# A change to a kernel

A Trainium2 kernel in raw Bass. Each change is traced through the code before it is run; then its result is given, and at the end why.

## The inputs

The reference program's inputs, by name, type and shape:

~~~text
x: float32 [16, 256, 256]
ctx_1024: float32 [16, 120, 256]
mask_BxS2_bk1: bool [16, 120]
L0_attn_ln1_g: float32 [256]
L0_attn_ln1_b: float32 [256]
L0_attn_ln2_g: float32 [256]
L0_attn_ln2_b: float32 [256]
L0_attn_time_decay: float32 [256]
L0_attn_time_first: float32 [256]
L0_attn_tmk: float32 [1, 1, 256]
L0_attn_tmv: float32 [1, 1, 256]
L0_attn_tmr: float32 [1, 1, 256]
L0_attn_Wk: float32 [256, 256]
L0_attn_Wv: float32 [256, 256]
L0_attn_Wr: float32 [256, 256]
L0_attn_Wo: float32 [256, 256]
L0_attn_f_tmk: float32 [1, 1, 256]
L0_attn_f_tmr: float32 [1, 1, 256]
L0_attn_fWk: float32 [1024, 256]
L0_attn_fWr: float32 [256, 256]
L0_attn_fWv: float32 [256, 1024]
L0_xattn_Wq: float32 [256, 256]
L0_xattn_Wk: float32 [256, 256]
L0_xattn_Wv: float32 [256, 256]
L0_xattn_Wo: float32 [256, 256]
L0_ffn_W_in: float32 [256, 1024]
L0_ffn_b_in: float32 [1024]
L0_ffn_W_out: float32 [1024, 256]
L0_ffn_b_out: float32 [256]
~~~

## The kernel

This version passes the check below. Parts that the changes do not touch are left out, as marked.

~~~python
from contextlib import ExitStack
import concourse.bass as bass
from concourse import mybir
ALU = mybir.AluOpType
ACT = mybir.ActivationFunctionType
AX = mybir.AxisListType
F32 = mybir.dt.float32
BF16 = mybir.dt.bfloat16
F32R = mybir.dt.float32r
I32 = mybir.dt.int32
P = 128
B, T, C = 16, 256, 256
S2 = 120
H, HD = 16, 16
HID = 1024
N = B * T
NT = N // P
# ... lines 18 to 20 left out
G = B // GB
CC = C // P
HC = HID // P
# ... lines 24 to 28 left out
def wait(eng, sem, g, per=1, k=0, back=0):
# ... lines 30 to 49 left out
class Memory:
    def __init__(self, nc, stack, whole=None, side="left"):
        self.nc, self.stack, self.whole, self.side = nc, stack, whole or stack, side
    def sb(self, name, shape, dt=F32):
        return self.stack.enter_context(self.nc.sbuf_tensor(name, list(shape), dt, side=self.side))
    def ps(self, name, shape=(P, 512), dt=F32):
        return self.stack.enter_context(self.nc.psum_tensor(name, list(shape), dt))
    def sem(self, name):
        return self.whole.enter_context(self.nc.semaphore(name))
# ... lines 59 to 74 left out
def refine(chain, dve, rstd, t, v):
    chain.link(dve.tensor_tensor(t, rstd, rstd, ALU.mult))
    chain.link(dve.tensor_tensor(t, t, v, ALU.mult))
    chain.link(dve.tensor_scalar(t, t, -0.5, 1.5, ALU.mult, ALU.add))
    chain.link(dve.tensor_tensor(rstd, rstd, t, ALU.mult))
def variance(chain, dve, stats, msum, var, vpe, t):
    chain.link(dve.tensor_tensor(msum, stats[:, :, 1], stats[:, :, 4], ALU.add))
    chain.link(dve.tensor_tensor(t, stats[:, :, 1], stats[:, :, 4], ALU.subtract))
    chain.link(dve.tensor_tensor(var, stats[:, :, 2], stats[:, :, 5], ALU.add))
    chain.link(dve.scalar_tensor_tensor(t, t, 0.25, t, ALU.mult, ALU.mult))
    chain.link(dve.scalar_tensor_tensor(var, var, 1.0 / C, t, ALU.mult, ALU.add))
    chain.link(dve.tensor_scalar(vpe, var, EPS, None, ALU.add))
# ... lines 87 to 99 left out
ROWS = HD * len(TERMS)
MASK_ROW = ROWS
MASKED = 1e30
LOADS = 4
STORES = 2
PIECES = 4
# ... lines 106 to 108 left out
def prepare_pass(nc, shared, dram):
    with ExitStack() as stack:
        m = Memory(nc, stack, shared["whole"])
# ... lines 112 to 115 left out
        ctx = m.sb("s_ctx", [S2, B, C])
# ... lines 117 to 119 left out
        values = m.sb("s_values", [S2, B, C])
# ... lines 121 to 125 left out
        mask_in = m.sb("s_mask_in", [B, S2], mybir.dt.uint8)
        mask_add = m.sb("s_mask_add", [B, S2], BF16)
        ps_c, ps_k, ps_v = ([m.ps(f"s_ps_{n}{i}") for i in range(2)] for n in "ckv")
        s = {n: m.sem("s_" + n) for n in """par_in w_in mask_in mask_add ident ctx_tr ctx_t k k1
            k_rest k2 k3 v v_out stored stats w_raw_in w_o1_in others w_hi w_lo exp_decay decay rows rows_set""".split()}
# ... lines 131 to 141 left out
        with nc.Block() as block:
            @block.sync
            def _(sp):
                x_tiles = dram["x"].rearrange("(n p) c -> p n c", p=P)
                contexts = dram["ctx"].rearrange("b s c -> s b c")
                def load_context(n):
                    some = slice(n * B // STORES, (n + 1) * B // STORES)
                    sp.dma_start(ctx[:, some, :], contexts[:, some, :]).then_inc(ctx_in[n], 16)
                def load_x(n):
                    some = slice(n * NT // LOADS, (n + 1) * NT // LOADS)
                    sp.dma_start(xs[:, some, :], x_tiles[:, some, :]).then_inc(x_in[n], 16)
# ... lines 153 to 167 left out
                for n in range(PIECES):
                    seqs = slice(n * B // PIECES, (n + 1) * B // PIECES)
                    done = (n + 1) * G // PIECES
                    sp.wait_ge(s["v_out"], done)
                    sp.dma_start(dram["values"][:, seqs, :], values[:, seqs, :]).then_inc(s["stored"], 16)
                    for part, ready in enumerate(("k1", "k2", "k3")):
                        sp.wait_ge(s[ready], done)
# ... lines 175 to 179 left out
            def _(pool):
# ... lines 181 to 184 left out
                pool.memset(decay_row[:], 0.0).then_inc(s["rows"], 1)
                pool.wait_ge(s["decay"], 1)
                pool.wait_ge(s["rows"], 1)
                for c in range(CC):
                    two = slice(c * GB, (c + 1) * GB)
                    pool.tensor_scalar(decay_row[:, two, :], decay_row[:, two, :], decay[:, c:c + 1], None, ALU.add).then_inc(s["rows"], 1)
                pool.wait_ge(s["rows"], 1 + CC)
                pool.memset(decay_row[:, :, 0:1], NEG_HUGE).then_inc(s["rows_set"], 1)
                for product in range(PRODUCED):
                    for c in range(CC):
                        for n, (parts, factor) in enumerate(((w_now, par[:, TMK + product, c:c + 1]), (w_before, others[:, product, c:c + 1]))):
                            pool.wait_ge(s["w_hi"], (product * CC + c) * 2 + n + 1)
                            pool.tensor_scalar(scaled[:], w_raw[:, product, c, :], factor, None, ALU.mult).then_inc(s["rows_set"], 1)
                            pool.wait_ge(s["rows_set"], (product * CC + c) * 2 + n + 2)
                            pool.tensor_tensor(parts[1][:, product, c, :], scaled[:], parts[0][:, product, c, :].bitcast(F32),
                                               ALU.subtract).then_inc(s["w_lo"], 1)
                            pool.wait_ge(s["w_lo"], (product * CC + c) * 2 + n + 1)
            @block.scalar
            def _(act):
                act.wait_ge(s["par_in"], 16)
                act.activation(rise[:], par[:, DECAY, :], ACT.Exp).then_inc(s["exp_decay"], 1)
                def high_parts(product):
                    if product == 0:
                        act.wait_ge(s["w_raw_in"], 16 * PRODUCED)
                        act.wait_ge(s["others"], 1)
                    for c in range(CC):
                        for parts, factor in ((w_now, par[:, TMK + product, c:c + 1]), (w_before, others[:, product, c:c + 1])):
                            act.activation(parts[0][:, product, c, :], w_raw[:, product, c, :], ACT.Copy, scale=factor).then_inc(s["w_hi"], 1)
# ... lines 213 to 216 left out
                def step(g, i):
# ... lines 218 to 222 left out
                    act.activation(values[:, bass.ds(g * GB, GB), :], ps_v[i][0:S2, :].rearrange("s (b c) -> s b c", b=GB),
# ... lines 224 to 235 left out
            def _(dve):
                dve.wait_ge(s["mask_in"], 16)
                dve.tensor_scalar(mask_add[:], mask_in[:], -1.0, MASKED, ALU.add, ALU.mult).then_inc(s["mask_add"], 1)
                dve.wait_ge(s["par_in"], 16)
                dve.tensor_scalar(others[:], par[:, TMK:TMK + PRODUCED, :], -1.0, 1.0, ALU.mult, ALU.add).then_inc(s["others"], 1)
# ... lines 241 to 246 left out
                def step(g, i):
                    wait(dve, s["k1"], g)
                    wait(dve, s["k3"], g, back=2)
                    dve.tensor_tensor(by_sequence(k_rest[i][:]), by_sequence(chunks(ps_k[i])), keys(0, g), ALU.subtract).then_inc(s["k_rest"], 1)
# ... lines 251 to 254 left out
                    dve.tensor_tensor(keys(2, g), by_sequence(k_rest[i][:]), keys(1, g), ALU.subtract).then_inc(s["k3"], 1)
                def factors():
# ... lines 257 to 264 left out
                    chain.link(dve.tensor_scalar(vpe_y, var_y, EPS, None, ALU.add))
# ... lines 266 to 346 left out
FACTOR_STEPS = 14
def factors(pool, stats, small, part, factor, root):
    a, z = FACTORS_OF[part % 2]
    msum, var, vpe, t, rstd, shift = (small[:, i, a:z] for i in (0, 1, 2, 3, 7, 8))
    done = part * FACTOR_STEPS
    def link(ins):
        nonlocal done
        done += 1
        ins.then_inc(factor, 1)
        pool.wait_ge(factor, done)
    link(pool.tensor_tensor(msum, stats[:, a:z, 1], stats[:, a:z, 4], ALU.add))
    link(pool.tensor_tensor(t, stats[:, a:z, 1], stats[:, a:z, 4], ALU.subtract))
    link(pool.tensor_tensor(var, stats[:, a:z, 2], stats[:, a:z, 5], ALU.add))
# ... lines 360 to 362 left out
    link(pool.tensor_tensor(var, var, t, ALU.add))
    link(pool.tensor_scalar(vpe, var, EPS, None, ALU.add))
# ... lines 365 to 367 left out
    link(pool.tensor_scalar(t, t, -0.5, 1.5, ALU.mult, ALU.add))
# ... lines 369 to 371 left out
def inverse_root(act, small, part, factor, root):
# ... lines 373 to 376 left out
    act.activation(small[:, 7, a:z], small[:, 4, a:z], ACT.Exp, scale=-0.5).then_inc(root, 1)
def mixes_pass(nc, shared, dram):
    with ExitStack() as stack:
        m = Memory(nc, stack, shared["whole"])
# ... lines 381 to 400 left out
        def whole(buf):
# ... lines 402 to 425 left out
        with nc.Block() as block:
            @block.sync
            def _(sp):
# ... lines 429 to 434 left out
                for raw, name in zip(shared["p_raw"], ("W_in_t", "W_out")):
                    sp.dma_start(raw[:], dram[name].rearrange("(h p) c -> p h c", p=P)).then_inc(cs["next_in"], 16)
# ... lines 437 to 440 left out
            def _(pool):
# ... lines 442 to 450 left out
                def low_weights(n, raw, parts):
                    pool.wait_ge(cs["w_hi"], n)
                    pool.tensor_tensor(parts[1][:], raw, parts[0][:].bitcast(F32), ALU.subtract).then_inc(cs["w_lo"], 1)
                def difference(g):
                    for c in range(CC):
                        wait(pool, cs["xn"], g, CC, c)
                        wait(pool, cs["mixed"], g, 2 * CC, 2 * CC - 1, back=1)
                        pool.tensor_tensor(pair(diff, c), c_xn[:, c, :, 1:T + 1], c_xn[:, c, :, 0:T], ALU.subtract).then_inc(cs["diff"], 1)
                def step(g):
                    for half in range(2):
                        pool.tensor_tensor(two(xs, g, half), two(xs, g, half), two(x1s, g, half), ALU.add).then_inc(cs["sum"], 1)
# ... lines 462 to 480 left out
            def _(act):
                def skipped(n):
                    act.activation(x1s[:, n:n + 1, :], xs[:, n:n + 1, :], ACT.Identity, bias=shift[:, n:n + 1],
                                   scale=rstd[:, n:n + 1]).then_inc(s["y"], 1)
                def normalised(g, j):
# ... lines 486 to 488 left out
                    act.activation(yhat[:, j:j + 1, :], xs[:, n:n + 1, :], ACT.Identity, bias=shift_y[:, n:n + 1],
                                   scale=rstd_y[:, n:n + 1]).then_inc(s["yhat"], 1)
# ... lines 491 to 494 left out
                def affine(g, i):
                    for c in range(CC):
                        wait(act, s["transposed"], g, CC, c)
                        wait(act, s["lo"], g, back=1)
                        act.activation(xn[:, c], ps_t[:, c, :].rearrange("p (b t) -> p b t", b=GB), ACT.Identity,
                                       bias=par[:, LN1_B, c:c + 1], scale=par[:, LN1_G, c:c + 1]).then_inc(s["xn"], 1)
# ... lines 501 to 503 left out
                def step(g, i):
# ... lines 505 to 510 left out
                    for c in range(CC):
                        two = slice(c * GB, (c + 1) * GB)
                        act.activation(at(e_new)[:, two, :], delta[:, two, :], ACT.Relu, bias=decay[:, c:c + 1],
                                       scale=-1.0).then_inc(s["new"], 1)
                    wait(act, s["new"], g, CC + 1, CC - 1)
                    act.activation(at(e_new), at(e_new), ACT.Exp, scale=-1.0).then_inc(s["new"], 1)
                    for c in range(CC):
                        two = slice(c * GB, (c + 1) * GB)
                        act.activation(at(e_old)[:, two, :], delta[:, two, :], ACT.Relu, bias=rise[:, c:c + 1]).then_inc(s["arg_old"], 1)
                    wait(act, s["arg_old"], g, CC, CC - 1)
                    act.activation(at(e_old), at(e_old), ACT.Exp, scale=-1.0).then_inc(s["old"], 1)
# ... lines 522 to 535 left out
                    act.activation(gate[:], gate[:], ACT.Exp, bias=GATE_LOG, scale=-1.0).then_inc(s["gate"], 1)
# ... lines 537 to 541 left out
                    act.activation(den[:], den[:], ACT.Exp, scale=-1.0).then_inc(s["rden"], 1)
                def root(part):
                    inverse_root(act, p_small if part == 2 else small, part, cs["factor"], cs["root"])
                def high_weights(raw, parts, came):
                    act.wait_ge(cs[came], 16)
                    act.activation(parts[0][:], raw, ACT.Copy).then_inc(cs["w_hi"], 1)
                def channel_normalise(g):
                    for j in range(GT):
# ... lines 550 to 552 left out
                        act.activation(yhat[:, j:j + 1, :], x1s[:, one, :], ACT.Identity, bias=c_shift[:, one],
                                       scale=c_rstd[:, one]).then_inc(cs["xhat"], 1)
                def project_normalise():
                    for j in range(GT):
                        if j == 0:
                            wait(act, cs["transposed"], G - 1, CC, CC - 1)
                        act.activation(yhat[:, j:j + 1, :], xs[:, j:j + 1, :], ACT.Identity, bias=p_small[:, 8, j:j + 1],
                                       scale=p_small[:, 7, j:j + 1]).then_inc(cs["xhat"], 1)
                def channel_affine(g):
                    for c in range(CC):
                        wait(act, cs["transposed"], g, CC, c)
                        wait(act, cs["mixed"], g, 2 * CC, 2 * CC - 1, back=1)
                        act.activation(c_xn[:, c, :, 1:T + 1], bank(ps_t, c), ACT.Identity, bias=col(LN2_B, c),
                                       scale=col(LN2_G, c)).then_inc(cs["xn"], 1)
# ... lines 567 to 572 left out
                def channel_step(g):
# ... lines 574 to 588 left out
                    for half in range(2):
                        wait(act, cs["r"], g, 2, half)
                        wait(act, cs["x"], g, 2, half, back=1)
                        act.activation(gated[:, half, :], ps_r[:, half, :], ACT.Tanh, scale=0.5).then_inc(cs["th"], 1)
# ... lines 593 to 624 left out
            def _(dve):
                def low_part(g, i):
                    wait(dve, s["hi"], g)
                    wait(dve, s["r"], g, CC, CC - 1, back=2)
                    dve.tensor_tensor(x_lo[i][:, :, :, 1:T + 1], xn[:], x_hi[i][:, :, :, 1:T + 1].bitcast(F32),
                                      ALU.subtract).then_inc(s["lo"], 1)
                def exponents(g):
                    wait(dve, s["k"], g, CC, CC - 1)
                    dve.tensor_tensor_scan(whole(top), whole(decay_row), ps_k[:].rearrange("p c t -> p (c t)"), NEG_HUGE,
                                           ALU.add, ALU.max).then_inc(s["top"], 1)
                    wait(dve, s["top"], g)
                    wait(dve, s["arg_old"], g, CC, CC - 1, back=1)
                    dve.tensor_tensor(later(delta), sequences(ps_k)[:, :, 1:T], top[:, :, 0:T - 1], ALU.subtract).then_inc(s["delta"], 1)
                    wait(dve, s["delta"], g)
                    for c in range(CC):
                        two = slice(c * GB, (c + 1) * GB)
                        dve.tensor_scalar(later(ratio)[:, two, :], later(delta)[:, two, :], par[:, FIRST, c:c + 1], LOG_RATIO,
                                          ALU.add, ALU.min).then_inc(s["limit"], 1)
# ... lines 643 to 651 left out
                def denominator(g):
                    wait(dve, s["old"], g)
                    dve.tensor_tensor_scan(whole(den_s), whole(e_old), whole(e_new), 0.0, ALU.mult, ALU.add).then_inc(s["den_s"], 1)
                def sums(g):
                    wait(dve, s["ratio"], g)
                    wait(dve, s["den_s"], g)
                    dve.tensor_tensor(den[:], before(den_s), ratio[:], ALU.add).then_inc(s["den_a"], 1)
                    wait(dve, s["ev"], g)
                    dve.tensor_tensor_scan(whole(num_s), whole(e_old), whole(ev), 0.0, ALU.mult, ALU.add).then_inc(s["num_s"], 1)
# ... lines 661 to 663 left out
                    dve.scalar_tensor_tensor(den[:], gate[:], 1.0, den[:], ALU.add, ALU.mult).then_inc(s["den"], 1)
                    wait(dve, s["rv"], g)
                    wait(dve, s["num_s"], g)
                    dve.tensor_tensor(num[:], num[:], before(num_s), ALU.add).then_inc(s["num"], 1)
                def residual(g):
# ... lines 669 to 671 left out
                    dve.tensor_tensor(x1s[:, four, :], x1s[:, four, :], ps_t[:].rearrange("p k (o c) -> p (k o) c", o=2),
                                      ALU.add).then_inc(s["x1"], 1)
# ... lines 674 to 692 left out
                def mix(g, buf, factor):
                    for c in range(CC):
                        wait(dve, cs["diff"], g, CC, c)
                        dve.scalar_tensor_tensor(pair(buf, c), pair(diff, c), col(factor, c), c_xn[:, c, :, 0:T],
                                                 ALU.mult, ALU.add).then_inc(cs["mixed"], 1)
                def low_mixed(g):
                    for c in range(CC):
                        wait(dve, cs["k_hi"], g, CC, c)
                        wait_mixed_key(dve, g, c)
                        dve.tensor_tensor(k_parts[1][:, c, :], xk[:, c, :], k_parts[0][:, c, :].bitcast(F32),
                                          ALU.subtract).then_inc(cs["k_lo"], 1)
                def mix_both(g):
                    for c in range(CC):
# ... lines 706 to 709 left out
                        for buf, factor in ((xk, F_TMK), (xr, F_TMR)):
                            dve.scalar_tensor_tensor(pair(buf, c), pair(diff, c), col(factor, c), c_xn[:, c, :, 0:T],
                                                     ALU.mult, ALU.add).then_inc(cs["mixed"], 1)
                def finish(g):
                    for half in range(2):
                        wait(dve, cs["out"], g, 2, half)
                        wait(dve, cs["th"], g, 2, half)
                        dve.scalar_tensor_tensor(gated[:, half, :], gated[:, half, :], 1.0, ps_v[:, half, :],
                                                 ALU.add, ALU.mult).then_inc(cs["gated"], 1)
                    for half in range(2):
                        wait(dve, cs["gated"], g, 2, half)
                        wait(dve, cs["sum"], g, 2, half)
                        dve.scalar_tensor_tensor(two(xs, g, half), halves(gated[:, half, :]), 0.5, two(xs, g, half),
                                                 ALU.mult, ALU.add).then_inc(cs["x"], 1)
# ... lines 724 to 727 left out
                def channel_step(g):
                    if within(g - 1):
                        finish(g - 1)
                    for k in range(HC + 1):
# ... lines 732 to 734 left out
                        if k > 0:
                            wait(dve, cs["hi"], g, HC, k - 1)
                            wait(dve, cs["square"], g, HC, k - 1)
                            dve.tensor_tensor(squares[1][:, k - 1, :], square[:, (k - 1) % 4, :],
                                              squares[0][:, k - 1, :].bitcast(F32), ALU.subtract).then_inc(cs["lo"], 1)
# ... lines 740 to 753 left out
            def _(pe):
# ... lines 755 to 762 left out
                def project(i, product, bank, done):
                    for co in range(CC):
                        terms = [(w[part_w][:, product, k, co * P:(co + 1) * P], x[i][:, k, :, at:at + T])
# ... lines 766 to 769 left out
                        last.then_inc(s[done], 1)
# ... lines 771 to 774 left out
                def values(g, i):
# ... lines 776 to 793 left out
                def step(g, i):
                    values(g, i)
# ... lines 796 to 829 left out
                def by_token(g, products, ps, done, chunks):
                    for j in range(GT):
# ... lines 832 to 834 left out
                                                 weight[:, k, :], start=(n == 0 and k == 0),
                                                 stop=(n == len(products) - 1 and k == chunks - 1))
                        if j % 2:
                            last.then_inc(cs[done], 1)
                def channel_step(g):
                    hidden_units(g)
                    wait(pe, cs["mixed"], g, 2 * CC, 2 * CC - 1)
                    wait(pe, cs["th"], g, 2, 1, back=1)
                    if first_of_channel(g):
                        wait(pe, s["arg_gate"], G - 1)
                        pe.wait_ge(cs["wr_in"], 16)
                    by_token(g, [(xr, w_r)], ps_r, "r", CC)
                    channel_transposes(g + 1)
                    if first_of_channel(g):
                        pe.wait_ge(cs["w_lo"], 2)
                        wait(pe, s["rv"], G - 1)
                    wait(pe, cs["lo"], g, HC, HC - 1)
                    wait(pe, cs["gated"], g, 2, 1, back=1)
                    by_token(g, [(squares[x_part], w_v[w_part]) for w_part, x_part in PRODUCTS], ps_v, "out", HC)
                transposes(0)
                pe.wait_ge(s["zeros"], 4)
                keys(0, 0)
                transposes(1)
                pairs(pe, step, G, first=3, last=3)
                wait(pe, s["delta"], G - 1)
                pe.wait_ge(cs["w_lo"], 1)
                groups(pe, channel_step, 1)
MAGIC = 1.5 * 2.0 ** 23
X_LEVELS, W_LEVELS = 32767.0, 127.0
LOADED = 16 * (2 * PARTS + 1)
# ... lines 865 to 870 stand in the diff
    first = 0
    for part in range(PARTS):
        copies = PARTS - part
        rows = slice(first * HD, (first + copies) * HD)
        sp.dma_start(q_pack[rows, :, :], dram["q_parts"][part, b].rearrange("(d o h) t -> d o (h t)", o=1, d=HD)
                     .to_broadcast([HD, copies, H * T])).then_inc(came, 16)
        sp.dma_start(k_pack[rows, :, :], dram["k_parts"][0:copies, b].rearrange("r (d h) s -> d r (h s)", d=HD)).then_inc(came, 16)
        first += copies
    sp.dma_start(k_pack[MASK_ROW:MASK_ROW + 1, :, :], dram["mask_add"][bass.ds(b, 1), :]
                 .rearrange("b (o s) -> b o s", o=1).to_broadcast([1, H, S2])).then_inc(came, 16)
def diagonal(v_block):
    flat = v_block[:].rearrange("s h w -> s (h w)")
    return bass.AP(flat.tensor, flat.offset, [list(flat.ap[0]), [4 * HD, H // 2], [3 * HD, 2], [1, HD]])
def project_pass(nc, shared, dram):
    with ExitStack() as stack:
        m = Memory(nc, stack, shared["whole"])
        chain, start = shared["chain"], shared["chain"].n
        xs, ident, stats, values = (shared[n] for n in ("xs", "ident", "stats", "values"))
        q_pack, k_pack, v_block, w_o = (shared[n] for n in ("q_pack", "k_pack", "v_block", "w_o"))
        ident_b, ones_block, top_parts = (shared[n] for n in ("ident_b", "ones_block", "top_parts"))
        w_in, w_out, in_back, out_back = (shared[n] for n in ("w_in", "w_out", "in_back", "out_back"))
        w_q, raw, ints, x_t, q_parts, q_rest, xhat = (shared["p_" + n] for n in "wq raw ints x_t q_parts q_rest xhat".split())
        largest = m.sb("p_largest", [P, HC])
        scale = [m.sb(f"p_scale{i}", [P, HC]) for i in range(2)]
        small = shared["p_small"]
        rstd, shift = small[:, 7, :], small[:, 8, :]
        ps_t = [m.ps(f"p_ps_t{c}") for c in range(CC)]
        ps_q = [[m.ps(f"p_ps_q{i}{c}") for c in range(CC)] for i in range(2)]
        ps_w = [m.ps(f"p_ps_w{c}", [P, HID], BF16) for c in range(CC)]
        s = {n: m.sem("p_" + n) for n in """xhat transposed x_t0 x_t1 q q1 q_rest q2 q3
            out0 out1 ones const ident scaled product ints turned attention_in rows_in""".split()}
        shared["q_stored"] = [s["out0"], s["out1"]]
        def sequences(buf):
            return buf.rearrange("p (b t) -> p b t", b=GB)
        with nc.Block() as block:
            @block.sync
            def _(sp):
                def step(g, i):
                    for part, q_done in enumerate(("q1", "q2", "q3")):
                        wait(sp, s[q_done], g, CC, CC - 1)
                        sp.dma_start(dram["q_parts"][part, g * GB:(g + 1) * GB].rearrange("b (c p) t -> p (b c) t", p=P),
                                     q_parts[i][:, part].rearrange("p b c t -> p (b c) t")).then_inc(s[f"out{i}"], 16)
                sp.dma_start(values[:, 0:VALUES_BEFORE, :], dram["values"][:, 0:VALUES_BEFORE, :]).then_inc(s["attention_in"], 16)
                sp.dma_start(w_o[:], dram["xWo"].rearrange("(k p) n -> p k n", p=P)).then_inc(s["attention_in"], 16)
                for g in range(G):
# ... lines 916 to 929 stand in the diff
            def wait_stored(eng, g, i):
                if not isinstance(g, int) or g >= 2:
                    eng.wait_ge(s[f"out{i}"], (g - i) * (16 * PARTS // 2))
# ... lines 933 to 943 stand in the diff
                for i in range(2):
                    pool.memset(v_block[i][:], 0.0).then_inc(s["const"], 1)
                pool.wait_ge(s["const"], 5)
                pool.affine_select(out=ident_b[:], in_=ident_b[:], compare_op=ALU.not_equal, fill=1.0, base=0,
                                   pattern=[[-1, P]], channel_multiplier=1).then_inc(s["ident"], 1)
                for e in range(2):
# ... lines 950 to 959 stand in the diff
                    for j in range(GT):
                        one = bass.ds(g * GT + j, 1)
                        if j == 0:
                            wait(act, s["transposed"], g, CC, CC - 1, back=2)
                        act.activation(xhat[:, j:j + 1, :], xs[:, one, :], ACT.Identity, bias=shift[:, one],
                                       scale=rstd[:, one]).then_inc(s["xhat"], 1)
                def first_chunk(g, i):
                    wait(act, s["transposed"], g, CC, 0, back=1)
                    wait(act, s["q"], g, CC, CC - 1, back=2)
                    act.activation(x_t[i][:, 0, :], ps_t[0][:], ACT.Copy).then_inc(s["x_t0"], 1)
                def step(g, i):
                    if within(g + 1):
                        first_chunk(g + 1, 1 - i)
                    if within(g + 2):
                        if isinstance(g, int) and g == 2:
                            act.wait_ge(shared["factor"], 4 * FACTOR_STEPS)
                        normalise(g + 2)
                    wait_stored(act, g, i)
                    for c in range(CC):
                        wait(act, s["q"], g, CC, c)
                        act.activation(q_parts[i][:, 0, :, c, :], sequences(ps_q[i][c][:]), ACT.Copy).then_inc(s["q1"], 1)
                    for c in range(CC):
                        wait(act, s["q_rest"], g, CC, c)
                        act.activation(q_parts[i][:, 1, :, c, :], sequences(q_rest[:, c]), ACT.Copy).then_inc(s["q2"], 1)
                normalise(1)
                inverse_root(act, small, 3, shared["factor"], shared["root"])
                pairs(act, step, G, first=3, last=3)
            @block.vector
            def _(dve):
                chain.on(dve)
                def scales(i, back):
                    chain.link(dve.tensor_reduce(largest[:], raw[i][:], AX.X, ALU.max, apply_absolute_value=True))
                    chain.link(dve.tensor_scalar(largest[:], largest[:], 1e-8, None, ALU.max))
                    chain.link(dve.tensor_scalar(back[:], largest[:], 1.0 / W_LEVELS, None, ALU.mult))
                    chain.link(dve.reciprocal(scale[i][:], largest[:]))
                    dve.tensor_scalar(scale[i][:], scale[i][:], W_LEVELS, None, ALU.mult).then_inc(s["scaled"], 1)
# ... lines 996 to 999 left out
                def step(g, i):
                    if within(g + 1):
                        second_chunk(g + 1, 1 - i)
                    for c in range(CC):
                        wait(dve, s["q1"], g, CC, c)
                        wait(dve, s["q3"], g, CC, c, back=1)
                        dve.tensor_tensor(sequences(q_rest[:, c]), sequences(ps_q[i][c][:]), q_parts[i][:, 0, :, c, :], ALU.subtract).then_inc(s["q_rest"], 1)
                    wait_stored(dve, g, i)
                    for c in range(CC):
                        wait(dve, s["q2"], g, CC, c)
                        wait(dve, s["q_rest"], g, CC, c)
                        dve.tensor_tensor(q_parts[i][:, 2, :, c, :], sequences(q_rest[:, c]), q_parts[i][:, 1, :, c, :], ALU.subtract).then_inc(s["q3"], 1)
                for g in range(3):
                    step(g, g % 2)
                    if g < 2:
                        scales(g, (in_back, out_back)[g])
                with dve.Fori(2, G // 2) as pair:
                    step(pair * 2 - 1, 1)
                    step(pair * 2, 0)
                step(G - 1, 1)
                for c in range(CC):
                    dve.wait_ge(s["turned"], c + 1)
                    dve.tensor_copy(w_in[:, c, :], ps_w[c][:])
            @block.tensor
            def _(pe):
                def transposes(g):
                    for c in range(CC):
                        wait(pe, s[f"x_t{c}"], g, back=2)
                        for j in range(GT):
                            if c == 0:
                                wait(pe, s["xhat"], g, GT, j, back=1)
                            last = pe.transpose(ps_t[c][:, j * P:(j + 1) * P], xhat[:, j, c * P:(c + 1) * P], ident[:])
                        last.then_inc(s["transposed"], 1)
                def step(g, i):
                    if within(g + 1) and not (isinstance(g, int) and g == 0):
                        transposes(g + 1)
                    for c in range(CC):
                        wait(pe, s[f"x_t{c}"], g, back=1)
                    for co in range(CC):
                        wait(pe, s["q_rest"], g, CC, co, back=2)
                        for k in range(CC):
                            last = pe.matmul(ps_q[i][co][:], w_q[:, k, co * P:(co + 1) * P], x_t[i][:, k, :],
                                             start=(k == 0), stop=(k == CC - 1))
                        last.then_inc(s["q"], 1)
                    if isinstance(g, int) and g == 0:
# ... lines 1045 to 1051 stand in the diff
                    last.then_inc(s["turned"], 1)
PAIRS = H // 2
OCTETS = 2
QUADS = H // 4
TILES = T // P
SCORES = TILES * QUADS
SLOTS = 2 * HD
def heads_of_pair(p):
    octet, q = p // 4, p % 4
    return [8 * octet + 4 * (q % 2) + q // 2 + 2 * j for j in range(2)]
def attention_pass(nc, shared, dram):
    with ExitStack() as stack:
        m = Memory(nc, stack, shared["whole"])
        xs, stats, values, x_max, x_min = (shared[n] for n in ("xs", "stats", "values", "x_max", "x_min"))
        q_pack, k_pack, v_block, w_o = (shared[n] for n in ("q_pack", "k_pack", "v_block", "w_o"))
        ident_b, ones_block, top_parts = (shared[n] for n in ("ident_b", "ones_block", "top_parts"))
        top = m.sb("a_top", [P, TILES, H])
        top_rest = m.sb("a_top_rest", [P, TILES, H])
        top_t = m.sb("a_top_t", [PARTS * H, T], BF16)
        probs = m.sb("a_probs", [S2, PAIRS, 2 * T])
        rsum = m.sb("a_rsum", [P, OCTETS, T])
        heads = [m.sb(f"a_heads{i}", [P, OCTETS, T]) for i in range(2)]
        ps_s, ps_p = ([m.ps(f"a_ps_{n}{i}") for i in range(2)] for n in "sp")
        ps_a = [m.ps(f"a_ps_a{o}", [P, 2, T]) for o in range(OCTETS)]
        ps_m, ps_top = m.ps("a_ps_m", [P, TILES, C]), m.ps("a_ps_top")
        top_bank = ps_top[:].bitcast(BF16)
        s = {n: m.sem("a_" + n) for n in """values_in top_in v_block
            scores top top_split top_tr top_t logits probs sums ln rsum heads wo x""".split()}
        rows_in = [m.sem(f"a_rows_in{i}") for i in range(SLOTTED)]
        def part_of_top(part):
            return top_parts[:, :, part * H:(part + 1) * H]
        with nc.Block() as block:
            @block.sync
            def _(sp):
                def load(b):
                    wait(sp, s["logits"], b, PAIRS, PAIRS - 1, back=SLOTTED)
                    load_rows(sp, dram, q_pack[b % SLOTTED], k_pack[b % SLOTTED], b, rows_in[b % SLOTTED])
# ... lines 1089 to 1102 stand in the diff
                if b >= LOADED_BEFORE:
                    eng.wait_ge(rows_in[b % SLOTTED], (b // SLOTTED + (b % SLOTTED >= LOADED_BEFORE)) * LOADED)
            @block.gpsimd
# ... lines 1106 to 1112 stand in the diff
                for b in range(B):
                    expand(b, b % 2)
            @block.scalar
            def _(act):
                def sums_inverse(b, o):
                    wait(act, s["sums"], b, OCTETS, o)
                    wait(act, s["heads"], b, OCTETS, o, back=1)
                    act.activation(rsum[:, o, :], ps_a[o][:, 1, :], ACT.Ln).then_inc(s["ln"], 1)
                    wait(act, s["ln"], b, OCTETS, o)
                    act.activation(rsum[:, o, :], rsum[:, o, :], ACT.Exp, scale=-1.0).then_inc(s["rsum"], 1)
                def step(b, i):
                    for p in range(PAIRS):
                        wait(act, s["logits"], b, PAIRS, p)
                        wait(act, s["sums"], b, OCTETS, p // 4, back=1)
                        act.activation(probs[:, p, :], ps_p[p % 2][0:S2, :], ACT.Exp, scale=HD ** -0.5).then_inc(s["probs"], 1)
                        if p == 1 and within(b - 1, B):
                            sums_inverse(b - 1, 1)
                        if p == 5:
                            sums_inverse(b, 0)
                act.preload_act_table_set("natural_log_exp_and_others")
                for b in range(B):
                    step(b, b % 2)
                sums_inverse(B - 1, 1)
            @block.vector
            def _(dve):
                def maxima(b, n):
                    wait(dve, s["scores"], b, SCORES, n)
                    if n == 0:
                        wait(dve, s["top_split"], b, 4, 3, back=1)
                    quad, tile = n // TILES, n % TILES
                    dve.tensor_reduce(top[:, tile, quad * 4:quad * 4 + 4],
                                      ps_s[n % 2][:, 0:4 * S2].rearrange("p (h s) -> p h s", h=4), AX.X, ALU.max,
                                      negate=True).then_inc(s["top"], 1)
                def split(b):
# ... lines 1147 to 1151 left out
                    dve.tensor_tensor(top_rest[:], top[:], part_of_top(0), ALU.subtract).then_inc(s["top_split"], 1)
# ... lines 1153 to 1155 left out
                    dve.tensor_tensor(part_of_top(2), top_rest[:], part_of_top(1), ALU.subtract).then_inc(s["top_split"], 1)
                def rows_of_maxima(b):
                    wait(dve, s["top_tr"], b)
                    wait(dve, s["top_in"], b, 16, 15, back=1)
                    dve.tensor_copy(top_t[:], top_bank[0:PARTS * H, 0:T]).then_inc(s["top_t"], 1)
# ... lines 1161 to 1164 left out
                def residual(b):
                    wait(dve, s["wo"], b)
                    for t in range(TILES):
                        one = bass.ds(b * TILES + t, 1)
                        dve.tensor_tensor_reduce(xs[:, one, :], xs[:, one, :], ps_m[:, t:t + 1, :], 1.0, NEG_HUGE, ALU.add, ALU.max,
# ... lines 1170 to 1179 left out
                def step(b, i):
                    ahead = within(b + 2, B)
                    for n in range(SCORES):
                        if ahead:
                            maxima(b + 2, n)
                        if n == 1:
                            if within(b + 1, B):
                                rows_of_maxima(b + 1)
                            if within(b - 2, B):
                                residual(b - 2)
                        if n == 2 and within(b - 2, B):
                            moments(b - 2)
                        if n == 3 and within(b - 1, B):
                            normalise(b - 1, 1 - i, 1)
                        if n == 6 and within(b - 2, B):
# ... lines 1195 to 1204 left out
                for b in range(B):
                    step(b, b % 2)
                residual(B - 2)
                normalise(B - 1, (B - 1) % 2, 1)
                for b in (B - 2, B - 1):
                    if b == B - 1:
# ... lines 1211 to 1214 left out
            def _(pe):
                def scores(b, n):
                    quad, tile = n // TILES, n % TILES
                    i = b % SLOTTED
# ... lines 1219 to 1224 left out
                    for j in range(4):
                        h = 4 * quad + j
                        last = pe.matmul(ps_s[n % 2][:, j * S2:(j + 1) * S2], q_pack[i][0:Q_ROWS, h, tile * P:(tile + 1) * P],
                                         k_pack[i][0:Q_ROWS, h, :], start=True, stop=True)
                    last.then_inc(s["scores"], 1)
                def logits(b, p):
                    i = b % SLOTTED
# ... lines 1232 to 1237 left out
                    for j, h in enumerate(heads_of_pair(p)):
                        last = pe.matmul(ps_p[p % 2][0:S2, j * T:(j + 1) * T], k_pack[i][0:ALL_ROWS, h, :],
                                         q_pack[i][0:ALL_ROWS, h, :], start=True, stop=True)
# ... lines 1241 to 1269 left out
                def step(b, i):
                    ahead, behind = within(b + 2, B), within(b - 1, B)
                    for p in range(PAIRS):
# ... lines 1273 to 1275 left out
                        if p == 1:
                            if within(b + 1, B):
# ... lines 1278 to 1289 left out
                for b in range(B):
                    step(b, b % 2)
                weigh(B - 1, (B - 1) % 2, 1)
                output(B - 1, (B - 1) % 2)
def column_in_all_rows(pe, column, ident, bank, ready, done):
    pe.wait_ge(ready, 1)
    pe.transpose(bank[:, 0:P], column.to_broadcast([P, P]), ident[:]).then_inc(done, 1)
def hidden_pass(nc, shared, dram):
    with ExitStack() as stack:
        m = Memory(nc, stack, shared["whole"])
# ... lines 1300 to 1308 left out
        one_largest, all_largest, x_scale, x_back = (m.sb(f"h_{n}", [P, 1]) for n in ("one", "all", "scale", "xback"))
# ... lines 1310 to 1316 left out
        with nc.Block() as block:
            @block.sync
            def _(sp):
                sp.dma_start(b_in[:], dram["b_in"]).then_inc(s["b_in"], 16)
                sp.dma_start(bias[:], dram["b_out"].to_broadcast([P, C])).then_inc(s["bias"], 16)
            @block.gpsimd
            def _(pool):
                pool.wait_ge(s["bias"], 16)
                pool.wait_ge(s["ready"], 1)
                def add_bias(g, i):
                    wait(pool, s["xhat"], g, GT, GT - 1)
                    four = xs[:, bass.ds(g * GT, GT), :]
                    pool.tensor_tensor(four, four, bias[:].rearrange("p (o c) -> p o c", o=1).to_broadcast([P, GT, C]), ALU.add)
                pairs(pool, add_bias, G)
            @block.scalar
            def _(act):
# ... lines 1333 to 1335 left out
                def take(g, i):
                    for c in range(CC):
                        wait(act, s["transposed"], g, CC, c)
                        wait(act, s["hid"], g, HC, HC - 1, back=2)
                        act.activation(hi[i][:, c, :], ps_t[i][c][:], ACT.Copy, bias=-MAGIC).then_inc(s["hi"], 1)
                def step(g, i):
                    for h in range(HC):
                        wait(act, s["hid"], g, HC, h)
                        act.activation(hidden[:, h, bass.ds(g * GN, GN)], ps_h[h % 4][:], ACT.Gelu, bias=b_in[:, h:h + 1],
                                       scale=back[:, h:h + 1]).then_inc(s["gelu"], 1)
# ... lines 1346 to 1350 left out
            def _(dve):
                chain.on(dve)
                norm_factors(chain, dve, stats, small)
                for end, x_end in enumerate((x_max, x_min)):
                    chain.link(dve.tensor_tensor(ends[:, end, :], x_end[:], rstd, ALU.mult))
                    chain.link(dve.tensor_tensor(ends[:, end, :], ends[:, end, :], shift, ALU.add))
# ... lines 1357 to 1365 left out
                def whole(g, i):
                    wait(dve, s["transposed"], g, CC, CC - 1, back=2)
                    for j in range(GT):
                        one = bass.ds(g * GT + j, 1)
                        dve.tensor_scalar(xhat[i][:, j:j + 1, :], xs[:, one, :], rstd[:, one], shift[:, one],
                                          ALU.mult, ALU.add).then_inc(s["xhat"], 1)
                    wait(dve, s["xhat"], g, GT, GT - 1)
                    dve.tensor_scalar(xhat[i][:], xhat[i][:], x_scale[:, 0:1], MAGIC, ALU.mult, ALU.add).then_inc(s["t"], 1)
                def rest(g, i):
                    for c in range(CC):
                        wait(dve, s["hi"], g, CC, c)
                        dve.scalar_tensor_tensor(lo[i][:, c, :], ps_t[i][c][:], MAGIC, hi[i][:, c, :],
                                                 ALU.subtract, ALU.subtract).then_inc(s["lo"], 1)
                def step(g, i):
                    for h in range(HC):
# ... lines 1381 to 1383 left out
                        if h == 5 and within(g + 2):
                            whole(g + 2, i)
# ... lines 1386 to 1389 left out
                whole(0, 0)
                whole(1, 1)
# ... lines 1392 to 1420 left out
PIECES_OF_FIRST = ((0, 1), (1, 2), (2, 4), (4, 8))
FIRST_ROUNDED_AT = (0, 1, 2, 3)
def output_pass(nc, shared, dram):
    with ExitStack() as stack:
        m = Memory(nc, stack, shared["whole"])
# ... lines 1426 to 1429 left out
        one_largest, all_largest, h_scale, h_back = (m.sb(f"o_{n}", [P, 1]) for n in ("one", "all", "scale", "hback"))
# ... lines 1431 to 1434 left out
        HALF_HC = HC // 2
# ... lines 1436 to 1446 left out
        with nc.Block() as block:
# ... lines 1448 to 1457 left out
            def _(act):
                act.wait_ge(s["ready"], 1)
                def rounded(g, n):
                    some = PIECES_OF_FIRST[n] if g == 0 else (n * HALF_HC, (n + 1) * HALF_HC)
                    act.activation(levels(g, *some), part(g, *some), ACT.Copy, scale=h_scale[:, 0:1]).then_inc(s["q"], 1)
                def step(g, i):
                    for h in range(ON_SCALAR):
# ... lines 1465 to 1468 left out
                        act.activation(hi[:, h, :], levels(g, h, h + 1), ACT.Copy, scale=out_back[:, h:h + 1]).then_inc(s["hi"], 1)
# ... lines 1470 to 1476 left out
            def _(dve):
# ... lines 1478 to 1485 left out
                def step(g, i):
                    for h in range(HC):
# ... lines 1488 to 1492 left out
                        dve.scalar_tensor_tensor(lo[:, h, :], levels(g, h, h + 1).rearrange("p o t -> p (o t)"), out_back[:, h:h + 1],
                                                 hi[:, h, :].bitcast(F32), ALU.mult, ALU.subtract).then_inc(s["lo"], 1)
# ... lines 1495 to 1502 left out
                def finish(g, i):
                    for k in range(2):
# ... lines 1505 to 1508 left out
                        dve.scalar_tensor_tensor(two(g, k), ps_o[i][k][:], h_back[:, 0:1], two(g, k),
                                                 ALU.mult, ALU.add).then_inc(s["x"], 1)
# ... lines 1511 to 1528 left out
def build(nc, dram):
    dram["q_parts"] = nc.dram_tensor("q_parts", [PARTS, B, C, T], BF16, kind="Internal").ap()
    dram["k_parts"] = nc.dram_tensor("k_parts", [PARTS, B, C, S2], BF16, kind="Internal").ap()
    dram["values"] = nc.dram_tensor("context_values", [S2, B, C], F32, kind="Internal").ap()
    dram["mask_add"] = nc.dram_tensor("mask_add", [B, S2], BF16, kind="Internal").ap()
    with ExitStack() as stack:
        m = Memory(nc, stack)
        shared = {
            "whole": stack,
# ... lines 1538 to 1545 left out
        with until_attended:
            with ExitStack() as early:
# ... lines 1548 to 1556 left out
                with ExitStack() as time_stack:
# ... lines 1558 to 1560 left out
                    with ExitStack() as until_stored:
                        shared["k_parts"] = Memory(nc, until_stored, side="right").sb("k_parts_all", [P, PARTS, B, CC, S2], BF16)
# ... lines 1563 to 1572 left out
            with ExitStack() as middle:
                m_middle = Memory(nc, middle)
                shared["values"] = m_middle.sb("values", [S2, B, C])
                shared["q_pack"] = [m_middle.sb(f"q_pack{i}", [P, H, T], BF16) for i in range(SLOTTED)]
                shared["k_pack"] = [m_middle.sb(f"k_pack{i}", [P, H, S2], BF16) for i in range(SLOTTED)]
                shared["v_block"] = [m_middle.sb(f"v_block{i}", [S2, H, 2 * HD]) for i in range(2)]
# ... lines 1579 to 1588 left out
def layout(inputs):
    import numpy as np
    a = {n: np.asarray(v) for n, v in inputs.items()}
    def by_dimension(w):
        return np.ascontiguousarray(w.T.reshape(C, H, HD).transpose(0, 2, 1).reshape(C, C))
# ... lines 1594 to 1615 left out
def kernel(**inputs):
# ... lines 1617 to 1620 left out
    dram = {n[3:]: nc.dram_tensor(n, v.shape, mybir.dt.from_np(v.dtype), kind="ExternalInput").ap() for n, v in arrays.items()}
    dram["out"] = nc.dram_tensor("out", (N, C), F32, kind="ExternalOutput").ap()
    build(nc, dram)
    result = run_bass_kernel_spmd(nc, [arrays], core_ids=[0])
    return result.results[0]["out"].reshape(B, T, C)
~~~

## The check

Each version is built for the chip and then run in the instruction-level simulator with its race detector on. The run must end, and the outputs must be finite and agree with the reference within bounds. A version can fail by a data race, a semaphore race, a deadlock, NaN or inf, wrong values, a read of memory that it has not written, or a refusal by the build. The simulator fills memory that was never written with NaN and refuses most reads of bytes that still belong to an earlier tile.

## Change 1, to the kernel above

~~~diff
--- before.py
+++ after.py
@@ -865,6 +865,8 @@
 SLOTTED = 5
 LOADED_BEFORE = 4
 VALUES_BEFORE = 4
+K_FILLS, Q_FILLS = 2, 4
+FILLS = K_FILLS + Q_FILLS
 Q_ROWS = MASK_ROW + 1
 ALL_ROWS = Q_ROWS + PARTS
 def load_rows(sp, dram, q_pack, k_pack, b, came):
@@ -916,14 +918,17 @@
                     step(g, g % 2)
                     if g == 1:
                         sp.wait_ge(s["out0"], 16 * PARTS)
-                        sp.wait_ge(s["ones"], 2 * SLOTTED)
+                        sp.wait_ge(s["ones"], FILLS)
                         load_rows(sp, dram, q_pack[0], k_pack[0], 0, s["rows_in"])
                     if g == 2:
+                        sp.wait_ge(s["ones"], 2 * FILLS)
                         load_rows(sp, dram, q_pack[1], k_pack[1], 1, s["rows_in"])
                     if g == 3:
                         sp.wait_ge(s["out1"], 16 * PARTS)
+                        sp.wait_ge(s["ones"], 3 * FILLS)
                         load_rows(sp, dram, q_pack[2], k_pack[2], 2, s["rows_in"])
                     if g == 4:
+                        sp.wait_ge(s["ones"], 4 * FILLS)
                         load_rows(sp, dram, q_pack[3], k_pack[3], 3, s["rows_in"])
                 sp.wait_ge(s["rows_in"], LOADED_BEFORE * LOADED)
                 sp.wait_ge(s["attention_in"], 2 * 16)
@@ -933,11 +938,14 @@
             @block.gpsimd
             def _(pool):
                 factors(pool, stats, small, 3, shared["factor"], shared["root"])
+                done = 0
                 for i in range(SLOTTED):
-                    pool.memset(k_pack[i][MASK_ROW:ALL_ROWS, :, :], 1.0).then_inc(s["ones"], 1)
-                    pool.wait_ge(s["ones"], 2 * i + 1)
-                    pool.memset(q_pack[i][MASK_ROW:MASK_ROW + 1, :, :], 1.0).then_inc(s["ones"], 1)
-                    pool.wait_ge(s["ones"], 2 * i + 2)
+                    rows = [k_pack[i][MASK_ROW:ALL_ROWS, n * H // K_FILLS:(n + 1) * H // K_FILLS, :] for n in range(K_FILLS)]
+                    rows += [q_pack[i][MASK_ROW:MASK_ROW + 1, n * H // Q_FILLS:(n + 1) * H // Q_FILLS, :] for n in range(Q_FILLS)]
+                    for some in rows:
+                        pool.memset(some, 1.0).then_inc(s["ones"], 1)
+                        done += 1
+                        pool.wait_ge(s["ones"], done)
                 pool.memset(ident_b[:], 0.0).then_inc(s["const"], 1)
                 pool.memset(ones_block[:], 0.0).then_inc(s["const"], 1)
                 pool.memset(top_parts[:], 0.0).then_inc(s["const"], 1)
@@ -950,10 +958,10 @@
                     pool.memset(ones_block[:, e, e * HD:(e + 1) * HD], 1.0)
                 for i, whole in enumerate((ints, w_out)):
                     pool.wait_ge(s["scaled"], i + 1)
-                    pool.tensor_tensor(raw[i][:], raw[i][:], scale[i][:].rearrange("p (h o) -> p h o", o=1).to_broadcast([P, HC, C]),
-                                       ALU.mult).then_inc(s["product"], 1)
-                    pool.wait_ge(s["product"], i + 1)
-                    pool.tensor_scalar(whole[:], raw[i][:], MAGIC, MAGIC, ALU.add, ALU.subtract).then_inc(s["ints"], 1)
+                    for h in range(HC):
+                        pool.tensor_scalar(raw[i][:, h, :], raw[i][:, h, :], scale[i][:, h:h + 1], None, ALU.mult).then_inc(s["product"], 1)
+                        pool.wait_ge(s["product"], i * HC + h + 1)
+                        pool.tensor_scalar(whole[:, h, :], raw[i][:, h, :], MAGIC, MAGIC, ALU.add, ALU.subtract).then_inc(s["ints"], 1)
             @block.scalar
             def _(act):
                 def normalise(g):
@@ -1045,7 +1053,7 @@
                         transposes(1)
                 pairs(pe, step, G, first=3)
                 pe.wait_ge(s["ident"], 1)
-                pe.wait_ge(s["ints"], 1)
+                pe.wait_ge(s["ints"], HC)
                 for c in range(CC):
                     for h in range(HC):
                         last = pe.transpose(ps_w[c][:, h * P:(h + 1) * P], ints[:, h, c * P:(c + 1) * P], ident_b[:])
@@ -1089,14 +1097,18 @@
                 def maxima_rows(b):
                     wait(sp, s["top_t"], b)
                     sp.dma_start(q_pack[b % SLOTTED][Q_ROWS:Q_ROWS + PARTS, :, :], top_t[:]).then_inc(s["top_in"], 16)
+                def more_values(n):
+                    some = slice((n + 1) * VALUES_BEFORE, (n + 2) * VALUES_BEFORE)
+                    sp.dma_start(values[:, some, :], dram["values"][:, some, :]).then_inc(s["values_in"], 16)
+                maxima_rows(0)
                 for stored in shared["q_stored"]:
                     sp.wait_ge(stored, 16 * PARTS * G // 2)
                 load(LOADED_BEFORE)
-                sp.dma_start(values[:, VALUES_BEFORE:B, :], dram["values"][:, VALUES_BEFORE:B, :]).then_inc(s["values_in"], 16)
-                maxima_rows(0)
                 for b in range(B):
                     if b + 1 < B:
                         maxima_rows(b + 1)
+                    if b < B // VALUES_BEFORE - 1:
+                        more_values(b)
                     if b >= 1 and b + LOADED_BEFORE < B:
                         load(b + LOADED_BEFORE)
             def wait_loaded(eng, b):
@@ -1106,7 +1118,7 @@
             def _(pool):
                 def expand(b, i):
                     if b == VALUES_BEFORE:
-                        pool.wait_ge(s["values_in"], 16)
+                        pool.wait_ge(s["values_in"], 16 * (B // VALUES_BEFORE - 1))
                     wait(pool, s["sums"], b, OCTETS, OCTETS - 1, back=2)
                     pool.tensor_copy(diagonal(v_block[i]), values[:, bass.ds(b, 1), :]
                                      .rearrange("s o (p e d) -> s (o p) e d", e=2, d=HD)).then_inc(s["v_block"], 1)
~~~

### Trace

1. Inventory.
   - Constants: `K_FILLS, Q_FILLS = 2, 4`, `FILLS = 6`.
   - SP, project pass: thresholds on `s["ones"]` become 6, 12, 18, 24 before the loads of slots 0 to 3.
   - Pool, project pass: the fills of `k_pack[i]` and `q_pack[i]` are split into six per slot, counted by `done`.
   - Pool: rounding of `raw[i]` goes per `h`; semaphores `product` and `ints`.
   - PE: `ints` threshold goes from 1 to `HC`.
   - SP, attention pass: `maxima_rows(0)` moves ahead of the stored waits and `load(4)`; the DMA of `values[:, 4:16]` becomes three, on `values_in`.
   - Pool, attention pass: the `values_in` threshold goes from 16 to 48.

2. Fill slices. `H = 16`, so the K pieces are heads 0:8 and 8:16, and the Q pieces are 0:4, 4:8, 8:12 and 12:16. Both sets cover every head. `MASK_ROW = HD * len(TERMS)`; rows `MASK_ROW:ALL_ROWS` and `MASK_ROW:MASK_ROW + 1` are the same as before, so the start partition does not move. Names in the list come from module scope or the enclosing function. Nothing becomes unwritten.

3. Fill counts. For i=0, `done` runs 1 to 6; for i=1, to 12; for i=2, to 18; for i=3, to 24; for i=4, to 30. Each fill is followed by `pool.wait_ge(s["ones"], done)`, so at most one increment is outstanding. Can SP pass 6 with a fill of slot 0 unfinished? The sixth increment belongs to the last Q piece of slot 0, and its five predecessors were each waited for. The load's mask row therefore lands after the memset of `k_pack[0]` row `MASK_ROW`. The same holds for slot 1 at 12, slot 2 at 18 and slot 3 at 24.

4. Slot 4 was covered by the old threshold of 10, and no SP wait in this pass covers it now. Does anything touch it early? The project pass loads slots 0 to 3 only; slot 4 is first loaded by `load(LOADED_BEFORE)` inside the next `nc.Block()`. Pool itself waits for 30 before the `ident_b` memset, so it cannot reach the end of its block with a slot 4 fill pending. The next pass already depends on the boundary between blocks: `top_parts` is memset by Pool here and written there by DVE, and `w_o` is loaded here for use there. SP's first access to slot 4 stands behind Pool's finished stream.

5. Can SP's new waits at g = 2, 3 and 4 hang? Pool starts with `factors(..., 3, ...)`, which needs ACT's `inverse_root(act, small, 3, ...)`, issued after `normalise(1)`. In the printed part that needs no SP store at so early a group. The fills then wait on nobody but Pool. The first threshold is smaller than the old one, and the later ones are met by a stream that never waits for SP. No cycle.

6. Rounding. For i=0, h=0: the in-place multiply of `raw[0][:, 0, :]` by `scale[0][:, 0:1]` increments `product` to 1; Pool waits for 0*8+0+1 = 1, then writes `ints[:, 0, :]`. For h=7 the wait is 8. For i=1, h=0 it is 9, and at the end 16. Each product is waited for before its read, which the Trainium skill asks where another Q7 core may have written; here the partitions are the same besides. Slices of different `h` are disjoint, so the next multiply does not touch what the current rounding reads.

7. Operands. `raw` is `[P, HC, C]` through `(h p) c -> p h c`, `scale` is fp32 `[P, HC]`, and the column is a `[P, 1]` pointer scalar. All are SBUF, with the form `tensor_scalar(..., factor, None, ALU.mult)` already used on Pool in the prepare pass. The column is the same factor that the broadcast supplied, so the values match. DVE reads `raw[i]` only in the `tensor_reduce` of `scales`, chained ahead of the `scaled` increment that Pool waits for; `scales(1)` writes `scale[1]` and `largest`, not `scale[0]`.

8. PE waits `ints >= HC` = 8. Could an increment of i=1 stand in for one of i=0? The ninth comes from Pool after its waits on `scaled >= 2` and `product >= 9`, on one queue that the Trainium skill calls strict FIFO for GpSimdE. Core by core, each share of the eighth rounding precedes its share of the ninth, and an instruction completes only when all eight cores are done. The eighth increment thus comes from `ints[:, 7, :]`, and all blocks are ready for the transposes. The total for i=0 is exactly 8, so no hang.

9. Attention SP order. `maxima_rows(0)` waits for `top_t` of b=0. Does that need `load(4)` or the values? It needs the scores and maxima of b=0 and the PE transposes; the operands of the scores are in slot 0, loaded before the pass. DVE's startup lines are left out; in the printed steps, b+1 rows follow maxima of b+2, so the startup covers b = 0 and 1, both within the four loaded slots. Slot 4 is first read by scores(4) in step 2. The stored waits still precede `load(4)`, which reads `q_parts` of b=4.

10. Trips of the SP loop. b=0: rows 1, values 4:8. b=1: rows 2, values 8:12, then `load(5)`, which waits for the logits of b=0. b=2: rows 3, values 12:16, then `load(6)`. From b=3 on no values remain, since `B // VALUES_BEFORE - 1 = 3`. The slices cover 4:16 exactly once.

11. Is the 48 met without a cycle? `expand(4)` waits for it. The last values DMA stands behind `maxima_rows(3)`, which needs `rows_of_maxima(3)` in DVE step 2 and maxima of b=4, whose load is already issued. Step 2 also runs `residual(0)` and work of b=1, using v_block of b below 4. Nothing there waits for `expand(4)`. `load(5)` needs the logits of b=0 and so `top_in` of b=0, issued first of all.

12. `values_in` is shared by three DMAs possibly in flight. The Trainium skill's DMA page warns that partial counts across DMAs are ambiguous; the only printed wait is for the full 16*3 = 48, which requires all three complete. Pool meanwhile reads `values[:, b]` for b = 0 to 3, disjoint from 4:16. DRAM `values` was written in the first pass.

13. `top_in`: can DMAs of rows 0 and 1 overlap? `rows_of_maxima(1)` waits for `top_in` of b=0 (16) before writing `top_t`, and SP waits for that write. The rows for b=5 in slot 0 still follow `load(5)`, which waits for the logits of b=0.

14. Forecast weighing. No certain or possible fault was found. The riskiest new access is `expand(4)` reading values that arrive in three DMAs, closed by the wait for 48; next is the slot load after partial fills, closed by `sp.wait_ge(s["ones"], n * FILLS)` with Pool's per-fill waits. The remaining doubt is the unseen startup of DVE and PE in the attention pass. The version is expected to pass.

Verdict before the run: it passes the check (chance of passing: 93 in 100).

### Result

The version passed the check.

## Why change 1 passed

A near version failed with a semaphore race:

~~~text
SemaphoreRace: Pool (I-4398) waits for semaphore $211 a_values_in >= 16, which can be met by SP (I-4270) (incremented it to 16) and also by SP (I-4284) (incremented it to 48): on hardware the wait may pass after either.
~~~

From that version to this one:

~~~diff
--- before.py
+++ after.py
@@ -1118,6 +1118,6 @@
             def _(pool):
                 def expand(b, i):
-                    if b % VALUES_BEFORE == 0 and b > 0:
-                        pool.wait_ge(s["values_in"], 16 * (b // VALUES_BEFORE))
+                    if b == VALUES_BEFORE:
+                        pool.wait_ge(s["values_in"], 16 * (B // VALUES_BEFORE - 1))
                     wait(pool, s["sums"], b, OCTETS, OCTETS - 1, back=2)
                     pool.tensor_copy(diagonal(v_block[i]), values[:, bass.ds(b, 1), :]
~~~

The riskiest place is `values_in`. SP now issues three DMAs, each `then_inc(s["values_in"], 16)`, and nothing makes SP wait for one before it issues the next. Pool waits only once, at `b == VALUES_BEFORE`, for `16 * (B // VALUES_BEFORE - 1)` = 48. Only all three completions together reach 48, so the wait has one meaning, and `expand(4)` to `expand(15)` all stand behind it.

The near version waited at b = 4, 8 and 12 for 16, 32 and 48. The message names the first of these: `a_values_in >= 16` can be met by the DMA that incremented it to 16 and also by the one that incremented it to 48. The deciding rule comes from the message and from the Trainium skill's DMA page: DMAs in flight on one semaphore can fill each other's counts, since their parts finish independently. A count of 16 then does not show that `values[:, 4:8, :]` has landed, and `expand(4)` could copy stale bytes. On a chip the same page makes this a real hazard; no chip run is shown.

The full wait costs no cycle: the third DMA stands behind `maxima_rows(3)`, and the printed lines leading there need no `expand(4)`. The fills stay ordered because Pool waits for each count of `ones` before the next fill.

The trace in hindsight. The forecast was right. Step 12 decided it: three DMAs may be in flight on `values_in`, and the only wait is for the full 48. Step 11 supplied the other half, that 48 can be reached. The recount of fills (6, 12, 18, 24, 30), of `product` (1 to 8, then 9 to 16) and of value slices (4:8, 8:12, 12:16) holds. Steps 9 and 11 leaned on left-out startup and step lines of DVE and PE; the pass settles that these neither hang nor race in the simulator. Step 5 rested on the left-out part of the factors; the pass settles that too.

To carry over. When one DMA is split into several on one semaphore with no wait between them, check that each consumer's wait counts every one of them whose increment is ordered neither after that wait nor after the increments it counts, and that the last one counted can be issued before that consumer is needed.
